# A change to a kernel

A Trainium2 kernel in raw Bass. Each change is traced through the code before it is run; then its result is given, and at the end why.

## The inputs

From the reference program:

~~~python
kernel_name = 'mk_cond_seq_d4_seqx_r4_7df1fe'
~~~

The reference program's inputs, by name, type and shape:

~~~text
x: float32 [4, 512, 512]
itok_B_17_1546: int32 [4]
itok_B_1_2: int32 [4]
_lenS: int32 [4]
L0_cond_Wq: float32 [512, 512]
L0_cond_Wk: float32 [512, 512]
L0_cond_Wv: float32 [512, 512]
L0_cond_Wp: float32 [512, 512]
L0_cond_bp: float32 [512]
L0_cond_cW1: float32 [512, 2048]
L0_cond_cb1: float32 [2048]
L0_cond_cW2: float32 [2048, 512]
L0_cond_cb2: float32 [512]
L0_cond_mW1: float32 [1024, 2048]
L0_cond_mb1: float32 [2048]
L0_cond_mW2: float32 [2048, 512]
L0_cond_mb2: float32 [512]
L1_cond_W_down: float32 [3, 512, 256]
L1_cond_b_down: float32 [3, 256]
L1_cond_W_up: float32 [3, 256, 512]
L1_cond_b_up: float32 [3, 512]
L1_cond_gamma: float32 [3, 512]
L1_cond_beta: float32 [3, 512]
L2_cond_Wq: float32 [512, 512]
L2_cond_Wk: float32 [512, 512]
L2_cond_Wv: float32 [512, 512]
L2_cond_Wp: float32 [512, 512]
L2_cond_bp: float32 [512]
L2_cond_cW1: float32 [512, 2048]
L2_cond_cb1: float32 [2048]
L2_cond_cW2: float32 [2048, 512]
L2_cond_cb2: float32 [512]
L2_cond_mW1: float32 [1024, 2048]
L2_cond_mb1: float32 [2048]
L2_cond_mW2: float32 [2048, 512]
L2_cond_mb2: float32 [512]
L3_cond_W_down: float32 [3, 512, 256]
L3_cond_b_down: float32 [3, 256]
L3_cond_W_up: float32 [3, 256, 512]
L3_cond_b_up: float32 [3, 512]
L3_cond_ln_w: float32 [3, 512]
L3_cond_ln_b: float32 [3, 512]
~~~

## The kernel

This version passes the check below. Parts that the changes do not touch are left out, as marked.

~~~python
from contextlib import ExitStack
import numpy as np
import concourse.bass as bass
from concourse import mybir
F32, F32R, I32 = mybir.dt.float32, mybir.dt.float32r, mybir.dt.int32
ACT, ALU, AX = mybir.ActivationFunctionType, mybir.AluOpType, mybir.AxisListType
P = 128
D = 512
T = 512
KT = D // P
HID = 2048
HC = 256
MC = HC // P
CH = HID // HC
BATCHES, GROUP, LAYERS, ROLES = 4, 2, 2, 3
ROUNDS = LAYERS * BATCHES // GROUP
EPS = 1e-5
SCALE = float(D) ** -0.5
PIECE = 1024
BLK = 256
STAGE_BLOCKS = 7
A11, A12, S1, S2, A22, S3, S4 = range(7)
UP_AT = {A11: 0, A12: 1, S1: 2, S2: 3, S3: 4, A22: 5, S4: 6}
DOWN_AT = {A11: 0, S1: 1, S2: 2, A12: 3, S3: 4, A22: 5, S4: 6}
PARTS = {"A": ((0, 4), (4, 3)), "C": ((0, 4), (4, 3)), "D": ((0, 3), (3, 4))}
# ... lines 26 to 29 left out
FOLDS = 2 * LAYERS
N_FOLD = 4 * FOLDS
SLOTS = 2 * CH
LASTS = (CH - 1, SLOTS - 1)
M_Y0, M_V0, M_S0, M_Y1, M_V1, M_T0, M_S1 = range(0, 28, KT)
M_O0, M_T1, M_O1 = (28, 29, 34, 35), 30, (36, 37, 38, 39)
M_ATT = 40
S_Y0, S_V0, S_Y1, S_V1, S_P0, S_P1 = range(0, 24, KT)
S_ATT = 24
Q1, Q5, Q6, Q2, Q7, Q4, Q3 = range(7)
PRODUCTS = 7
WEIGHT = {Q1: A11, Q2: A12, Q5: S1, Q6: S2, Q4: A22, Q7: S3, Q3: S4}
# ... lines 42 to 50 left out
RING_GROUP = {("A", 0): 0, ("C", 0): 4, ("A", 1): 8, ("C", 1): 11, ("D", 0): 11, ("D", 1): 14}
RING_D = 14
RING = 18
def ring_of(part):
    at = {}
    for q, block in WEIGHT.items():
        pos = (DOWN_AT if part == "D" else UP_AT)[block]
        for group, (first, n) in enumerate(PARTS[part]):
            if first <= pos < first + n:
                at[q] = RING_GROUP[part, group] + pos - first
    return at
RING_A, RING_C, RING_DQ = ring_of("A"), ring_of("C"), ring_of("D")
# ... lines 63 to 77 left out
ATT_BUILDS = 10
ATT_T = {T1: 1, T3: 2, T2: 3, T4: 4}
# ... lines 80 to 85 left out
def seven(n):
    return CH <= n < SLOTS - 1
def amid(n):
    return CH < n < SLOTS - 1
def counts(per_slot):
    before, total = [], 0
    for n in range(SLOTS):
        before.append(total)
        total += per_slot(n)
    return before, total
# ... lines 96 to 100 left out
ROUND_HSUMS = len(HID_SUMS) * (SLOTS - 1 - CH)
# ... lines 102 to 104 left out
def weight_stream():
    ops, pieces = [], []
    def plain(r, name, at):
        pieces.append(((r, name), at))
        ops.append((r, name))
    def staged_up(r, n):
        pieces.append(((r, "A", n), n % 2 if n < CH else 0))
        if n >= CH:
            pieces.append(((r, "C", n), 1))
    def up(r, n, group):
        if group == 0:
            staged_up(r, n)
        for part in "A" if n < CH else "AC":
            ops.append((r, part, n, group))
    def down(r, n):
        pieces.append(((r, "D", n), 2))
        ops.append((r, "D", n))
    def seven_down(r, n, group):
        if group == 0:
            pieces.append(((r, "D", n), 2))
        ops.append((r, "D", n, group))
# ... lines 126 to 128 left out
    for r in range(ROUNDS):
# ... lines 130 to 141 left out
        for n in range(CH + 1, SLOTS):
            seven_down(r, n - 1, 0)
            ops.append((r, "A", n, 1))
            seven_down(r, n - 1, 1)
            ops.append((r, "C", n, 1))
            if n + 1 < SLOTS:
                up(r, n + 1, 0)
        adapter_down(r)
        down(r, SLOTS - 1)
# ... lines 151 to 157 left out
W_AT = {key: N_FOLD + n + 1 for n, key in enumerate(OPS)}
# ... lines 159 to 161 left out
    LAST_OP[op_key[:3]] = W_AT[op_key]
STAGE_NTH, STAGE_FREE = {}, {}
stage_held, stage_loads = [[], [], []], [0, 0, 0]
for piece_key, stage_at in PIECES:
    stage_loads[stage_at] += 1
# ... lines 167 to 186 stand in the diff
        cursor = [1152]
        def place(name, shape, dt=F32, at=None):
            size = 4
            for n in shape[1:]:
                size *= n
            if at is None:
                at = cursor[0]
                cursor[0] = (at + size + 31) // 32 * 32
            return nc.alloc_sbuf_tensor_at(name, shape, dt, offset=at)
        def sem(name):
            return ctx.enter_context(nc.semaphore(name))
# ... lines 198 to 209 left out
        stage = [place(f"stage{n}", [P, STAGE_BLOCKS, BLK]) for n in range(3)]
        fold_staging = place("fold_staging", [P, 4, PIECE], F32, at=stage_at)
        xs = place("xs", [P, GROUP, KT, T])
        ring = place("ring", [P, 2, RING * BLK], F32R)
# ... lines 214 to 216 left out
        vec = place("vec", [P, LAYERS, NVEC])
        avec = place("avec", [P, LAYERS * BATCHES, NAVEC])
        cbias = place("cbias", [P, LAYERS * BATCHES, KT])
# ... lines 220 to 227 left out
        nmax = place("nmax", [P, GROUP * KT])
        rsum = place("rsum", [P, GROUP * KT])
        rinv = place("rinv", [P, GROUP * KT])
        bank = [ctx.enter_context(nc.psum_tensor(f"bank{i}", [P, 512], F32)) for i in range(4)]
        pair = [ctx.enter_context(nc.psum_tensor(f"bank{i}{i + 1}", [P, 2, 512], F32)) for i in (4, 6)]
# ... lines 233 to 239 stand in the diff
        x_in, x_early, x_res, x_kept = (sem(n) for n in ("x_in", "x_early", "x_res", "x_kept"))
        small_in, role_in, avec_in = sem("small_in"), sem("role_in"), sem("avec_in")
        const_ready, iota_ready, code_ready, hot_ready, cbias_ready = (
            sem(n) for n in ("const_ready", "iota_ready", "code_ready", "hot_ready", "cbias_ready"))
        att_done, at_hi, at_lo = sem("att_done"), sem("at_hi"), sem("at_lo")
        smax_done, nmax_ready, exp_done, rinv_done, p_ready = (
            sem(n) for n in ("smax_done", "nmax_ready", "exp_done", "rinv_done", "p_ready"))
        x_hi, x_lo = sem("x_hi"), sem("x_lo")
        attn_f, attn_t, attn_hi, attn_lo = (sem(n) for n in ("attn_f", "attn_t", "attn_hi", "attn_lo"))
        cms_t, cms_hi, cms_lo = (sem(n) for n in ("cms_t", "cms_hi", "cms_lo"))
        prod_done, down_done, snapped, combined, gelu_done, h_hi, h_lo, added = (
            sem(n) for n in ("prod_done", "down_done", "snapped", "combined", "gelu_done", "h_hi", "h_lo", "added"))
        hid_sum = sem("hid_sum")
        res_added = [sem(f"res_added{b}") for b in range(GROUP)]
        z_ready, z_hi, z_lo = (sem(n) for n in ("z_ready", "z_hi", "z_lo"))
        ada_done, ada_raw, ada_hi, ada_lo, ada_added = (
            sem(n) for n in ("ada_done", "ada_raw", "ada_hi", "ada_lo", "ada_added"))
        sum_step, ls_hi_ready, ls_lo_ready, stat_done, centred, squared, std_ready, rstd_ready, scaled, x_final = (
            sem(n) for n in ("sum_step", "ls_hi_ready", "ls_lo_ready", "stat_done", "centred", "squared",
                             "std_ready", "rstd_ready", "scaled", "x_final"))
        out_done = sem("out_done")
# ... lines 261 to 274 left out
        def block_hi(t, block, j=0, n=2):
            return t[:, HI_AT[block] + j:HI_AT[block] + j + n, :]
        def block_lo(t, block, j=0, n=2):
            return t[:, LO_AT[block] + j:LO_AT[block] + j + n, :]
# ... lines 279 to 288 left out
        def staged(key):
            first, n = PARTS[key[1]][key[3]] if len(key) == 4 else (0, 4)
            return stage[STAGE_OF[key[:3]]][:, first:first + n, :]
        def ring_part(key, h):
            if len(key) == 4:
                at, n = RING_GROUP[key[1], key[3]], PARTS[key[1]][key[3]][1]
            else:
                at, n = RING_D if key[1] == "D" else PLAIN_RING[key[1]], 4
# ... lines 297 to 308 stand in the diff
            return r * ROUND_DOWNS + DOWN_BEFORE[n] + DOWN_ORDER[n + 1 in LASTS].index(q) + 1
        def added_at(r, n, b, m):
            return seven_down_at(r, n, LAST_DRAIN[b, m // 2 * 2]) if seven(n) else plain_down_at(r, n, b, m)
        def down_at(r, n, b):
            return plain_down_at(r, n, b, KT - 1)
        def down_end(r, n):
            return r * ROUND_DOWNS + DOWN_BEFORE[n] + (PRODUCTS if seven(n) else GROUP * KT)
        def prod_at(r, n, q):
            return r * ROUND_PRODUCTS + PROD_BEFORE[n] + UP_ORDER[amid(n)].index(q) + 1
        def plain_at(r, tile):
            return r * ROUND_PRODUCTS + PLAIN_DONE[tile]
        def prod8_at(r, part, q):
            return r * ROUND_PRODUCTS + PROD_BEFORE[CH] + PRODUCTS * part + ORDER8[part].index(q) + 1
# ... lines 322 to 327 left out
        def hidden_at(r, n, tile):
            return r * ROUND_HIDDEN + HID_BEFORE[n] + split_order(n).index(tile) + 1
        def operand_at(r, n, blk):
            return r * ROUND_HIDDEN + HID_BEFORE[n] + HID_SPLIT.index(blk) + 1
# ... lines 332 to 335 left out
        def hsum_at(r, n, blk):
            return r * ROUND_HSUMS + len(HID_SUMS) * (n - CH) + HID_SUMS.index(blk) + 1
        def gelu_at(r, n, tile):
            order = (0, 1, 2, 3) if n == 0 else (0, 2, 3, 1) if amid(n) or n == CH else (0, 3, 1, 2)
            return (r * SLOTS + n) * 4 + order.index(tile) + 1
        block = ctx.enter_context(nc.Block())
        @block.sync
        def _(sp):
            def load(key, src):
# ... lines 345 to 356 stand in the diff
                    sp.wait_ge(fold_out[w], layer * 16 + 16)
# ... lines 358 to 370 stand in the diff
                role = sp.value_load(role_sb[0:1, (r % 2) * GROUP + b:(r % 2) * GROUP + b + 1], min_val=0, max_val=ROLES - 1)
                src = ada_w[bass.ds(((r // 2) * ROLES + role) * 2 + q, 1), :, :].rearrange("a p n -> (a p) n")
                load((r, "du"[q] + str(b)), src)
            def keep_x(r):
                to = x_mid[r] if r < 2 else out[r - 2]
                done = x_kept if r < 2 else out_done
                for n in range(GROUP * KT):
                    sp.wait_ge(x_final, r * GROUP * KT + n + 1)
                    sp.dma_start(to[:, n // KT, n % KT, :], xs[:, n // KT, n % KT, :]).then_inc(done, 16)
            for q in range(N_FOLD):
                if q >= 4:
                    sp.wait_ge(w_lo, q - 3)
                sp.dma_start(fold_staging[:, q % 4, :], fold_w[q - q % 4 + FOLD_ORDER[q % 4]]).then_inc(fold_in[q % 4], 16)
            sp.wait_ge(role_in, 16)
# ... lines 385 to 391 stand in the diff
                    if r - 1 < 2:
                        sp.wait_ge(x_kept, 16 * GROUP * KT * r)
                    else:
# ... lines 395 to 400 stand in the diff
                        load_ada(r, 0, 0)
                        load_ada(r, 1, 0)
                    if n >= CH:
                        load_down(r, n)
                    if CH <= n + 1 < SLOTS:
                        load_up(r, n + 1, "C")
# ... lines 407 to 410 left out
                if r + 1 < ROUNDS:
                    sp.wait_ge(prod_done, prod_at(r, SLOTS - 1, Q3))
                    sp.dma_start(pc[:, :, :, :], x_t[1] if r == 0 else x_mid[r - 1]).then_inc(x_early, 16)
                    load_attend(r + 1)
            keep_x(ROUNDS - 1)
            sp.wait_ge(out_done, 16 * 2 * GROUP * KT)
        @block.gpsimd
        def _(pool):
            pool.memset(ident[:, :], 0.0).then_inc(iota_ready, 1)
            pool.memset(mean_f[:, :], 1.0 / D)
# ... lines 421 to 426 left out
            pool.dma_start(vec[:, :, :], vecs).then_inc(small_in, 16)
            pool.dma_start(code_i[:, :], codes.to_broadcast((P, BATCHES))).then_inc(small_in, 16)
            pool.wait_ge(role_in, 16)
            for n in range(BATCHES):
                role = pool.value_load(role_sb[0:1, n:n + 1], min_val=0, max_val=ROLES - 1)
# ... lines 432 to 453 stand in the diff
                    pool.wait_ge(h_lo, operand_at(r, n, B11))
                    pool.tensor_tensor(raw[:, 0, :], raw[:, 0, :], raw[:, 2, :], ALU.subtract).then_inc(hid_sum, 1)
                elif blk == T3:
                    pool.wait_ge(gelu_done, gelu_at(r, n, 3))
                    pool.wait_ge(hid_sum, hsum_at(r, n, T1))
                    pool.tensor_tensor(raw[:, 2, :], raw[:, 3, :], raw[:, 2, :], ALU.subtract).then_inc(hid_sum, 1)
                elif blk == T2:
                    pool.wait_ge(h_lo, operand_at(r, n, B22))
                    pool.wait_ge(hid_sum, hsum_at(r, n, T3))
                    pool.tensor_tensor(raw[:, 3, :], raw[:, 0, :], raw[:, 3, :], ALU.add).then_inc(hid_sum, 1)
# ... lines 464 to 467 left out
            def residual(r, b):
                if b == 0:
                    if r == 0:
                        pool.wait_ge(x_in, 16)
                    else:
# ... lines 473 to 481 stand in the diff
                    sum_ahead(r, n)
                residual(r, 0)
                for n in range(CH, SLOTS):
                    if n > CH:
                        hidden_sum(r, n - 1, T4)
                    else:
                        residual(r, 1)
                    sum_ahead(r, n)
                    if n < SLOTS - 1:
# ... lines 491 to 498 stand in the diff
                last = len(parts) - 1
                for n, (lh, ll, rh, rl) in enumerate(parts):
                    if ready:
                        ready(n)
                    pe.matmul(dst, lh, rh, start=start and n == 0, stop=False, skip_group_check=not start)
                    pe.matmul(dst, lh, rl, start=False, stop=False, skip_group_check=not start)
                    done = pe.matmul(dst, ll, rh, start=False, stop=n == last, skip_group_check=not start)
                if done_sem is not None:
                    done.then_inc(done_sem, 1)
            def plain_w(name, lo, hi):
                at = PLAIN_RING[name] * BLK
                return ring[:, 0, at + lo:at + hi], ring[:, 1, at + lo:at + hi]
            def fold(f):
# ... lines 512 to 514 left out
                for m in range(KT):
# ... lines 516 to 518 left out
                    for k in range(KT):
                        lh, ll = operand(0, k)
                        parts.append((lh[:, m * P:(m + 1) * P], ll[:, m * P:(m + 1) * P], *operand(1, k)))
                    tile(bank[4 * (f % 2) + m][:, :], parts, fold_done,
                         (lambda k: pe.wait_ge(w_lo, 4 * f + 2 + k // 2 * 2)) if m == 0 else None)
            def project_y(b, m, dst):
                tile(dst, [(*plain_w(f"A{k // 2}", (k % 2) * D + m * P, (k % 2) * D + (m + 1) * P),
                            half_hi(xa, b, k), half_lo(xa, b, k)) for k in range(KT)], att_done)
            def project_v(b, m, dst):
                tile(dst, [(half_hi(xa, b, k)[:, m * P:(m + 1) * P], half_lo(xa, b, k)[:, m * P:(m + 1) * P],
                            *plain_w(f"U{k // 2}", (k % 2) * D, (k % 2 + 1) * D)) for k in range(KT)], att_done)
# ... lines 530 to 547 left out
            def attend(r):
                before = r - 1
# ... lines 550 to 552 left out
                for m in range(KT):
                    if r == 0:
                        pe.wait_ge(fold_raw, 8 + m + 1)
                    else:
                        pe.wait_ge(ada_added, before * GROUP * KT + KT + m + 1)
                    project_y(0, m, bank[m][:, :])
                if r:
                    norm_stat(before, 0, (4, 5))
                pe.wait_ge(w_lo, W_AT[r, "U1"])
                for m in range(KT):
                    if r == 0:
                        pe.wait_ge(fold_raw, 12 + KT)
                    elif m >= 2:
                        pe.wait_ge(centred, before * GROUP * KT + (m - 1) * KT)
# ... lines 567 to 570 left out
                if r:
                    pe.wait_ge(at_lo, s0 + S_V0 + 2)
                    norm_stat(before, 1, (6, 7))
                pe.wait_ge(x_lo, 4 * r + 4)
                pe.wait_ge(at_lo, s0 + S_V0 + KT)
                for m in range(KT):
                    if r and m >= 2:
                        pe.wait_ge(std_ready, before * GROUP + (m - 1))
# ... lines 579 to 601 left out
            def operand(src, blocks, q):
                return [(ring[:, 0, blocks[q] * BLK + j * P:blocks[q] * BLK + (j + 1) * P],
                         ring[:, 1, blocks[q] * BLK + j * P:blocks[q] * BLK + (j + 1) * P],
                         src[:, HI_AT[OPERAND[q]] + j, :], src[:, LO_AT[OPERAND[q]] + j, :]) for j in range(2)]
            def product(r, n, q):
# ... lines 607 to 609 left out
                def operand_ready(k):
                    if n == 1 and k == 0:
                        pe.wait_ge(attn_lo, r * ATT_BUILDS + ATT_BUILT[OPERAND[q]])
                    if n > CH and k == 2 and q in (Q1, Q7 if n in LASTS else Q3):
                        pe.wait_ge(w_lo, W_AT[r, "C", n, int(q != Q1)])
                tile(bank[BANK[q]][:, :], parts, prod_done, operand_ready, start=q in FRESH)
            def up_plain(r):
                def weights(m, k):
                    at = PLAIN_RING["P"] * BLK + (2 * k + m) * P
# ... lines 619 to 621 left out
                for m in range(2):
                    tile(bank[m][:, :], [(*weights(m, 2 * half + j), xa[:, HI_AT[blk] + j, :], xa[:, LO_AT[blk] + j, :])
                                         for half, blk in enumerate((B11, B21)) for j in range(2)], prod_done)
# ... lines 625 to 631 left out
            def up_parted(r):
                n = CH
                pe.wait_ge(w_lo, W_AT[r, "A", n, 1])
# ... lines 635 to 643 left out
                pe.wait_ge(w_lo, W_AT[r, "C", n, 1])
# ... lines 645 to 647 left out
            def up(r, n, q):
                if q == Q1:
                    pe.wait_ge(w_lo, W_AT[r, "A", n, 0])
                    if n == 1:
                        pe.wait_ge(gelu_done, gelu_at(r, 0, 0))
                    elif n == CH + 1:
# ... lines 654 to 656 left out
                elif q == Q5:
                    if n == 1:
                        pe.wait_ge(gelu_done, gelu_at(r, 0, 1))
                    elif n == CH + 1:
# ... lines 661 to 663 left out
                elif q == Q6:
                    pe.wait_ge(snapped, snap_at_(r, n, COPY_P1))
                elif q in (Q7, Q3):
                    pe.wait_ge(w_lo, W_AT[r, "A", n, 1])
                    pe.wait_ge(snapped, snap_at_(r, n, COPY_U2))
                elif q == Q4:
                    pe.wait_ge(combined, comb_at(r, n, C22))
                product(r, n, q)
            def down_product(r, n, q):
                pe.wait_ge(w_lo, W_AT[r, "D", n, int(q not in (Q1, Q5, Q6))])
                pe.wait_ge(h_lo, operand_at(r, n, OPERAND[q]))
                before = {Q6: Q1, Q7: Q6, Q4: Q7, Q3: Q5, Q2: Q3}
                if q in before:
                    pe.wait_ge(added, seven_down_at(r, n, before[q]))
                elif n > CH:
# ... lines 679 to 682 left out
                two, at, tiles = pair[int(q in (Q5, Q3, Q2))], RING_DQ[q] * BLK, HID_AT[OPERAND[q]]
# ... lines 684 to 687 left out
            def down(r, n, b):
                if b == 0:
                    pe.wait_ge(w_lo, W_AT[r, "D", n])
# ... lines 691 to 693 left out
                for m in range(KT):
                    if b:
                        pe.wait_ge(added, plain_down_at(r, n, 0, m))
                    elif n == SLOTS - 1:
                        pe.wait_ge(added, seven_down_at(r, n - 1, Q4 if m < 2 else Q2))
                    elif n:
                        pe.wait_ge(added, plain_down_at(r, n - 1, 1, m))
                    tile(bank[4 + m][:, :],
                         [(ring[:, 0, (RING_D * BLK + k * D + m * P):(RING_D * BLK + k * D + (m + 1) * P)],
                           ring[:, 1, (RING_D * BLK + k * D + m * P):(RING_D * BLK + k * D + (m + 1) * P)],
# ... lines 704 to 714 left out
            def mlp(r):
                for n in range(SLOTS):
                    if n == 0:
                        up_plain(r)
                    elif n == CH:
                        up_parted(r)
                    elif n < CH:
# ... lines 722 to 733 left out
                    elif n < SLOTS - 1:
# ... lines 735 to 753 left out
            def adapt(r, between=None):
# ... lines 755 to 761 left out
                for b in range(GROUP):
                    pe.wait_ge(w_lo, W_AT[r, f"u{b}"])
                    pe.wait_ge(ada_lo, r * GROUP * MC + MC * (b + 1))
                    for m in range(KT):
                        if b == 0:
                            pe.wait_ge(added, added_at(r, SLOTS - 1, 1, m))
                        tile(bank[(4 if b == 0 else 0) + m][:, :],
                             [(*plain_w(f"u{b}", k * D + m * P, k * D + (m + 1) * P),
# ... lines 770 to 800 left out
        def _(act):
            def split_hi(key):
                piece = key[:3]
                act.wait_ge(stage_in[STAGE_OF[piece]], 16 * STAGE_NTH[piece])
                act.activation(ring_part(key, 0), staged(key), ACT.Copy).then_inc(w_hi, 1)
            def up_hi(r, n, group):
                for part in "A" if n < CH else "AC":
                    split_hi((r, part, n, group))
# ... lines 809 to 827 left out
            def attend(r):
                before, m0, layer, t0 = r - 1, r * M_ATT, r // 2, r * len(ATT_T)
                if r:
                    act.wait_ge(ada_done, before * 12 + 12)
                    split_hi((r, "U1"))
                    norm_sums(before, 0)
                plain_hi(m0 + M_Y0, lambda m: bank[m][:, :], yp_hi)
                x_split(r, 1)
                if r:
                    norm_squares(before)
                    norm_sums(before, 1)
                plain_hi(m0 + M_V0, lambda m: bank[V0_BANKS[m]][:, :], lambda m: half_hi(vc, 0, m))
                exps(r, 0, bank[0:4])
                if r:
                    norm_std(before, (6, 7))
# ... lines 843 to 848 left out
                def attn(b, m):
                    act.wait_ge(att_done, m0 + (M_O0, M_O1)[b][m] + 1)
                    act.activation(pc[:, b, m, :], bank[4 + m][:, :], ACT.Identity,
                                   bias=vec[:, layer, BP + m:BP + m + 1]).then_inc(attn_f, 1)
# ... lines 853 to 889 left out
            def slot8(r):
# ... lines 891 to 893 left out
                split_hi((r, "A", n + 1, 0))
# ... lines 895 to 898 left out
                split_hi((r, "C", n + 1, 0))
# ... lines 900 to 923 left out
            def take(r, n, q, to):
                act.wait_ge(prod_done, prod_at(r, n, q))
                act.activation(to, bank[BANK[q]][:, :], ACT.Copy).then_inc(snapped, 1)
# ... lines 927 to 940 left out
            def sum_hi(r, n, blk):
# ... lines 942 to 944 left out
                elif seven(n - 1):
# ... lines 946 to 948 left out
            def seven_slot(r, n):
                last = n in LASTS
                split_hi((r, "D", n - 1, 0))
                split_hi((r, "A", n, 1))
                act.wait_ge(down_done, down_end(r, n - 2))
                if n == CH + 1:
# ... lines 955 to 961 left out
                    split_hi((r, "D", n - 1, 1))
                else:
                    split_hi((r, "D", n - 1, 1))
# ... lines 965 to 972 left out
                split_hi((r, "C", n, 1))
# ... lines 974 to 977 left out
                if last:
# ... lines 979 to 985 left out
                    split_hi((r, "D", n))
                else:
                    operand_b_hi(r, n, B11)
                    split_hi((r, "A", n + 1, 0))
                    act.wait_ge(combined, comb_at(r, n, C12))
                    gelu(r, n, 2, raw[:, 2, :])
                    split_hi((r, "C", n + 1, 0))
# ... lines 993 to 999 left out
                if last:
# ... lines 1001 to 1006 left out
            def slot(r, n):
                first, last = n == 0, n in LASTS
                if not first:
# ... lines 1010 to 1014 left out
                if not first:
                    split_hi((r, "D", n - 1))
# ... lines 1017 to 1025 left out
                if not first:
                    act.wait_ge(down_done, down_at(r, n - 1, 0))
                hidden_hi(r, n, 0)
                if last:
                    act.wait_ge(down_done, down_at(r, n - 1, 1))
                    hidden_hi(r, n, 3)
                    split_hi((r, "D", n))
# ... lines 1033 to 1037 left out
                if last:
# ... lines 1039 to 1041 left out
            def adapt(r):
# ... lines 1043 to 1047 left out
                act.wait_ge(down_done, down_at(r, SLOTS - 1, 1))
# ... lines 1049 to 1066 left out
            def norm_squares(r):
                for n in range(GROUP * KT):
# ... lines 1069 to 1071 left out
                    elif n >= KT:
# ... lines 1073 to 1078 left out
            def fold_hi(f):
                if f >= 2:
                    act.wait_ge(fold_done, KT * (f - 1))
                for n, q in enumerate(FOLD_ORDER):
                    act.wait_ge(fold_in[n], 16 * (f + 1))
                    act.activation(fold_piece(f, q)[0], fold_stage(n), ACT.Copy).then_inc(w_hi, 1)
            def fold_copy(f):
                if f >= 2:
                    act.wait_ge(fold_out[f % 2], 16)
                for m in range(KT):
                    act.wait_ge(fold_done, KT * f + m + 1)
                    act.activation(pc[:, f % 2, m, :], bank[4 * (f % 2) + m][:, :], ACT.Copy).then_inc(fold_raw, 1)
# ... lines 1091 to 1115 stand in the diff
            fold_copy(0)
            fold_hi(2)
            fold_copy(1)
            fold_hi(3)
            act.wait_ge(x_in, 16)
            x_split(0, 0)
# ... lines 1122 to 1129 stand in the diff
            act.wait_ge(small_in, 32)
            act.wait_ge(avec_in, 16 * LAYERS * BATCHES)
            for r in range(ROUNDS):
# ... lines 1133 to 1140 stand in the diff
                    elif n < CH:
                        slot(r, n)
                    else:
                        seven_slot(r, n)
                adapt(r)
            last = (ROUNDS - 1) * GROUP * KT
            for b in range(GROUP):
                for k in range(KT):
                    act.wait_ge(centred, last + KT * b + k + 1)
                    act.activation(pc[:, b, k, :], xs[:, b, k, :], ACT.Square).then_inc(squared, 1)
                norm_std(ROUNDS - 1, (6, 7), (2, 4), (b,))
            for n in range(GROUP * KT):
                act.wait_ge(scaled, last + n + 1)
# ... lines 1154 to 1157 left out
        @block.vector
        def _(dve):
            def split_lo(key):
                dve.wait_ge(w_hi, W_AT[key])
                dve.tensor_tensor(ring_part(key, 1), staged(key), f32(ring_part(key, 0)), ALU.subtract).then_inc(w_lo, 1)
            def up_lo(r, n, group):
                for part in "A" if n < CH else "AC":
                    split_lo((r, part, n, group))
# ... lines 1166 to 1187 left out
            def x_split(r, b):
                src = xs if r == 0 else pc
                for h, k in enumerate(range(0, KT, 2)):
# ... lines 1191 to 1199 left out
            def attend(r):
                before, m0, s0, t0, f0 = r - 1, r * M_ATT, r * S_ATT, r * ATT_BUILDS, r * GROUP * KT
                step0 = r * len(ATT_T)
                if r:
                    norm_sums(before)
# ... lines 1205 to 1207 left out
                if r:
                    norm_centre(before, 0)
                    norm_centre(before, 1)
                    norm_square_sums(before)
# ... lines 1212 to 1214 left out
                if r:
                    norm_rstd(before, 0)
                split_lo((r, "P"))
                plain_lo(s0 + S_V1, lambda m: bank[m][:, :], lambda m: half_hi(vc, 1, m), lambda m: half_lo(vc, 1, m))
                if r:
                    norm_scale(before, 0)
                plain_lo(s0 + S_P0, lambda m: bank[4 + m][:, :], lambda m: ph_hi[:, m, :], lambda m: ph_lo[:, m, :])
                if r:
                    norm_rstd(before, 1)
                    norm_affine(before, 0)
                softmax(r, 1, m0 + M_S1, bank[0:4])
                if r:
                    norm_scale(before, 1)
                    norm_affine(before, 1)
# ... lines 1229 to 1257 left out
            def slot8(r):
                n = CH
                def combine8(q, to, other):
                    dve.wait_ge(prod_done, prod8_at(r, 1, q))
                    dve.tensor_tensor(to, bank[BANK8[q]][:, :], other, ALU.add).then_inc(combined, 1)
# ... lines 1263 to 1265 left out
                split_lo((r, "A", n + 1, 0))
# ... lines 1267 to 1271 left out
                split_lo((r, "C", n + 1, 0))
# ... lines 1273 to 1277 left out
            def seven_add(r, n, q):
# ... lines 1279 to 1283 left out
                elif n > CH:
# ... lines 1285 to 1288 left out
                if n == CH and q in FIRST_DRAIN:
                    for j in range(2):
                        bias = vec[:, r // 2, MB2 + m + j:MB2 + m + j + 1]
                        if minus:
                            done = dve.scalar_tensor_tensor(acc[:, j, :], acc[:, j, :], bias, src[:, j, :], ALU.add, ALU.subtract)
                        else:
                            done = dve.scalar_tensor_tensor(acc[:, j, :], src[:, j, :], bias, acc[:, j, :], ALU.add, ALU.add)
                elif minus:
                    done = dve.tensor_tensor(acc, acc, src[:, :, :], ALU.subtract)
                else:
                    done = dve.tensor_tensor(acc, src[:, :, :], acc, ALU.add)
                done.then_inc(added, 1)
            def down_add(r, n, b, m):
                dve.wait_ge(down_done, plain_down_at(r, n, b, m))
                src = bank[4 + m][:, :]
                if n == 0:
                    row = 2 * r + b
                    dve.wait_ge(attn_lo, (r + 1) * ATT_BUILDS)
                    done = dve.tensor_scalar(pc[:, b, m, :], src, cbias[:, row, m:m + 1], None, ALU.add)
                else:
                    acc = (pc if n < CH else xs)[:, b, m, :]
                    dve.wait_ge(added, added_at(r, n - 1, b, m))
                    done = dve.tensor_tensor(acc, src, acc, ALU.add)
                done.then_inc(added, 1)
            def combine(r, n, which):
                q, to = (Q7, 3) if which == C22 else (Q3, 2)
                dve.wait_ge(snapped, snap_at_(r, n, COPY_P5))
                dve.wait_ge(prod_done, prod_at(r, n, q))
                dve.wait_ge(h_lo, raw_free(r, n, to))
                if to == 3 and seven(n - 1):
                    dve.wait_ge(hid_sum, hsum_at(r, n - 1, T4))
                dve.tensor_tensor(raw[:, to, :], bank[BANK[q]][:, :], snap[:, 0, :], ALU.add).then_inc(combined, 1)
# ... lines 1321 to 1332 left out
            def seven_slot(r, n):
                last = n in LASTS
                split_lo((r, "D", n - 1, 0))
                if n > CH + 1:
                    seven_add(r, n - 2, Q2)
                split_lo((r, "A", n, 1))
                if n > CH + 1:
                    split_lo((r, "D", n - 1, 1))
# ... lines 1341 to 1344 left out
                else:
# ... lines 1346 to 1351 left out
                    split_lo((r, "D", n - 1, 1))
# ... lines 1353 to 1355 left out
                split_lo((r, "C", n, 1))
                seven_add(r, n - 1, Q3)
                if last:
# ... lines 1359 to 1366 left out
                    split_lo((r, "D", n))
# ... lines 1368 to 1371 left out
                else:
                    hidden_lo(r, n, B11)
                    split_lo((r, "A", n + 1, 0))
# ... lines 1375 to 1377 left out
                    split_lo((r, "C", n + 1, 0))
# ... lines 1379 to 1381 left out
            def slot(r, n):
                first, last = n == 0, n in LASTS
                hidden_lo(r, n - 1, 2)
                hidden_lo(r, n - 1, 3)
                split_lo((r, "D", n - 1))
# ... lines 1387 to 1392 left out
                if last:
# ... lines 1394 to 1396 left out
                    split_lo((r, "D", n))
# ... lines 1398 to 1405 left out
                if not last:
# ... lines 1407 to 1446 left out
            def adapt(r, more):
# ... lines 1448 to 1455 left out
                for b in range(GROUP):
                    for k in range(KT):
                        dve.wait_ge(ada_done, r * 12 + 4 + KT * b + k + 1)
                        dve.scalar_tensor_tensor(xs[:, b, k, :], bank[(4 if b == 0 else 0) + k][:, :],
                                                 avec[:, 2 * r + b, BU + k:BU + k + 1], xs[:, b, k, :],
                                                 ALU.add, ALU.add).then_inc(ada_added, 1)
# ... lines 1462 to 1465 left out
            def norm_sum3(r, what, b, terms, ready):
                at = r * 12 + 6 * what + 3 * b
                for n in range(3):
# ... lines 1469 to 1472 left out
                    dve.tensor_tensor(lsum[:, b, :], lsum[:, b, :] if n else terms(0), terms(n + 1),
                                      ALU.add).then_inc(sum_step, 1)
# ... lines 1475 to 1483 left out
            def norm_centre(r, b, at=None):
                dve.wait_ge(stat_done, r * 4 + (b + 1 if at is None else at))
# ... lines 1486 to 1499 left out
            def norm_affine(r, b):
                row = 2 * r + b
                for k in range(KT):
                    dve.wait_ge(scaled, r * GROUP * KT + KT * b + k + 1)
                    dve.tensor_scalar(xs[:, b, k, :], xs[:, b, k, :], avec[:, row, GA + k:GA + k + 1],
                                      avec[:, row, BE + k:BE + k + 1], ALU.mult, ALU.add).then_inc(x_final, 1)
# ... lines 1506 to 1524 left out
            for layer in range(LAYERS):
                for n in range(BATCHES):
                    dve.tensor_tensor(cbias[:, BATCHES * layer + n, :], hot[:, n, :], vec[:, layer, CB2:CB2 + KT],
                                      ALU.add).then_inc(cbias_ready, 1)
            dve.wait_ge(avec_in, 16 * LAYERS * BATCHES)
            dve.wait_ge(cbias_ready, LAYERS * BATCHES)
# ... lines 1531 to 1555 left out
def kernel(**inputs):
# ... lines 1557 to 1562 left out
    fold_w, cms_w, mod_w, vecs = [], [], [], []
# ... lines 1564 to 1591 left out
~~~

## The check

Each version is built for the chip and then run in the instruction-level simulator with its race detector on. The run must end, and the outputs must be finite and agree with the reference within bounds. A version can fail by a data race, a semaphore race, a deadlock, NaN or inf, wrong values, a read of memory that it has not written, or a refusal by the build. The simulator fills memory that was never written with NaN and refuses most reads of bytes that still belong to an earlier tile.

## Change 1, to the kernel above

~~~diff
--- before.py
+++ after.py
@@ -167,20 +167,30 @@
     STAGE_NTH[piece_key] = stage_loads[stage_at]
     STAGE_FREE[piece_key] = LAST_OP[stage_held[stage_at][-1]] if stage_held[stage_at] else N_FOLD
     stage_held[stage_at].append(piece_key)
-PREPARED = {}
+PIECES_READY = []
 for prep_n in range(1, SLOTS):
-    PREPARED[prep_n] = [("A", prep_n)]
+    PIECES_READY.append(("A", prep_n))
     if prep_n >= CH:
-        PREPARED[prep_n].append(("C", prep_n))
+        PIECES_READY.append(("C", prep_n))
         if seven(prep_n - 1):
-            PREPARED[prep_n].append(("D", prep_n - 1))
-COPIES = {"A": 4, "C": 4, "D": 4, "E": 7}
-PIECE_AT = {piece: n for n, piece in enumerate(p for ps in PREPARED.values() for p in ps if p[0] != "E")}
-AHEAD = 4
+            PIECES_READY.append(("D", prep_n - 1))
+PIECE_AT = {piece: n for n, piece in enumerate(p for p in PIECES_READY if p[0] != "E")}
+COPIES = {"A": 7, "C": 7, "D": 4, "E": 7}
+EARLY = (2, 3)
+BATCHES_READY, READY_IN = {}, {}
+for prep_layer in range(LAYERS):
+    prep_left = list(PIECES_READY)
+    for prep_n in range(-len(EARLY) if prep_layer == 0 else 0, SLOTS):
+        prep_size = EARLY[prep_n] if prep_n < 0 else 2 if prep_n < CH else 3
+        BATCHES_READY[prep_layer, prep_n], prep_left = prep_left[:prep_size], prep_left[prep_size:]
+        for piece in BATCHES_READY[prep_layer, prep_n]:
+            READY_IN[prep_layer, piece] = prep_n
+def batch_count(layer, n, per_piece):
+    return sum(per_piece(kind) for before in range(layer + 1) for kind, _ in BATCHES_READY.get((before, n), ()))
 PLAIN_RING = {"P": 4, "A0": 0, "A1": 4, "U0": 8, "U1": 14, "d0": 0, "d1": 4, "u0": 8, "u1": 14}
 def build(nc, x_t, codes, roles, fold_w, cms_w, mod_w, ada_w, vecs, avecs, out):
     folded = nc.dram_tensor("folded", (FOLDS, 2, P, PIECE), F32, kind="Internal").ap()
-    ready_w = nc.dram_tensor("ready_w", (LAYERS, len(PIECE_AT), P, STAGE_BLOCKS, BLK), F32, kind="Internal").ap()
+    ready_w = nc.dram_tensor("ready_w", (LAYERS, len(PIECE_AT), STAGE_BLOCKS, P, BLK), F32, kind="Internal").ap()
     x_mid = nc.dram_tensor("x_mid", (2, P, GROUP, KT, T), F32, kind="Internal").ap()
     ctx = ExitStack()
     with ctx:
@@ -233,7 +243,8 @@
         bank += [two[:, j, :] for two in pair for j in range(2)]
         stage_in = [sem(f"stage_in{n}") for n in range(3)]
         w_hi, w_lo = sem("w_hi"), sem("w_lo")
-        copied, summed_once, prepared = ({n: sem(f"{name}{n}") for n in PREPARED} for name in ("copied", "summed_once", "prepared"))
+        copied, summed_once, prepared = ({n: sem(f"{name}{n + len(EARLY)}") for n in range(-len(EARLY), SLOTS - 1)}
+                                         for name in ("copied", "summed_once", "prepared"))
         fold_in = [sem(f"fold_in{i}") for i in range(4)]
         fold_done, fold_raw = sem("fold_done"), sem("fold_raw")
         fold_out = [sem("fold_out0"), sem("fold_out1")]
@@ -297,12 +308,9 @@
             return ring[:, h, at * BLK:(at + n) * BLK].rearrange("p (k n) -> p k n", k=n)
         def ready_piece(layer, kind, n):
             return ready_w[layer, PIECE_AT[kind, n], :, :, :]
-        def prepared_in(r, n):
-            if r == 0 and 1 <= n and n + AHEAD < SLOTS:
-                return 0, n + AHEAD
-            if r % 2 and r // 2 + 1 < LAYERS and 1 <= n < SLOTS:
-                return r // 2 + 1, n
-            return None
+        def batch_in(r, n):
+            layer = 0 if r == 0 else r // 2 + 1 if r % 2 else LAYERS
+            return layer if BATCHES_READY.get((layer, n)) else None
         def plain_down_at(r, n, b, m):
             return r * ROUND_DOWNS + DOWN_BEFORE[n] + b * KT + m + 1
         def seven_down_at(r, n, q):
@@ -345,12 +353,38 @@
                 at = STAGE_OF[key]
                 sp.wait_ge(w_lo, STAGE_FREE[key])
                 sp.dma_start(stage[at][:, 0:4, :].rearrange("p k n -> p (k n)"), src).then_inc(stage_in[at], 16)
-            def load_ready(key, slot):
+            def load_ready(key):
                 layer, at = key[0] // 2, STAGE_OF[key]
                 to = stage[at]
+                n = READY_IN[layer, key[1:]]
                 sp.wait_ge(w_lo, STAGE_FREE[key])
-                sp.wait_ge(prepared[slot], 32 * len(PREPARED[slot]) * (layer + 1))
-                sp.dma_start(to[:, :, :], ready_piece(layer, *key[1:])).then_inc(stage_in[at], 16)
+                sp.wait_ge(prepared[n], 16 * batch_count(layer, n, lambda kind: 2))
+                sp.dma_start(to[:, :, :], ready_piece(layer, *key[1:]).rearrange("b p n -> p b n")).then_inc(stage_in[at], 16)
+            def prepare(layer, slot):
+                under = ((A11, 0, 0), (A12, 0, 1), (S4, 0, 1), (S1, 1, 0), (S3, 1, 0), (S2, 1, 1), (A22, 1, 1))
+                for kind, n in BATCHES_READY[layer, slot]:
+                    to = ready_piece(layer, kind, n)
+                    if n < CH:
+                        piece = cms_w[2 * (layer * CH + n) + (kind == "E"), :, :]
+                    else:
+                        piece = mod_w[3 * (layer * CH + n - CH) + "ACD".index(kind), :, :]
+                    if kind == "D":
+                        halves = piece.rearrange("p (k m n) -> p k m n", k=2, m=2)
+                        for first, last, m in ((A11, A12, 0), (S1, S2, 1), (S3, A22, 1)):
+                            first, last = DOWN_AT[first], DOWN_AT[last]
+                            sp.dma_start(to[first:last + 1:last - first, :, :].rearrange("b p n -> p b n"),
+                                         halves[:, :, m, :]).then_inc(copied[slot], 16)
+                        sp.dma_start(to[DOWN_AT[S4], :, :], halves[:, 1, 0, :]).then_inc(copied[slot], 16)
+                    elif kind == "E":
+                        chunks = cms_w[2 * (layer * CH + n - 1) + 1, :, :], piece
+                        for block, m, k in under:
+                            sp.dma_start(to[DOWN_AT[block], :, :].rearrange("p (k n) -> p k n", k=2),
+                                         chunks[k].rearrange("p (k m n) -> p k m n", k=2, m=2)[:, :, m, :]).then_inc(copied[slot], 16)
+                    else:
+                        halves = piece.rearrange("p (k m n) -> p k m n", k=4, m=2)
+                        for block, m, k in under:
+                            sp.dma_start(to[UP_AT[block], :, :].rearrange("p (k n) -> p k n", k=2),
+                                         halves[:, 2 * k:2 * k + 2, m, :]).then_inc(copied[slot], 16)
             def load_attend(r):
                 layer = r // 2
                 for w, names in enumerate((("A0", "A1"), ("U0", "U1"))):
@@ -358,13 +392,13 @@
                     for q, name in enumerate(names):
                         load((r, name), folded[2 * layer + w, q, :, :])
             def load_up(r, n, part="A"):
-                load_ready((r, part, n), n)
+                load_ready((r, part, n))
             def load_down(r, n):
                 layer = r // 2
                 if n < CH:
                     load((r, "D", n), cms_w[2 * (layer * CH + n) + 1, :, :])
                 elif seven(n):
-                    load_ready((r, "D", n), n + 1)
+                    load_ready((r, "D", n))
                 else:
                     load((r, "D", n), mod_w[3 * (layer * CH + n - CH) + 2, :, :])
             def load_ada(r, b, q):
@@ -385,7 +419,12 @@
             load_attend(0)
             for r in range(ROUNDS):
                 load((r, "P"), cms_w[2 * (r // 2) * CH, :, :])
+                if r == 0:
+                    sp.wait_ge(fold_out[1], 16 * LAYERS)
+                    prepare(0, -2)
                 load_up(r, 1)
+                if r == 0:
+                    prepare(0, -1)
                 load_down(r, 0)
                 if r:
                     keep_x(r - 1)
@@ -395,6 +434,8 @@
                         sp.wait_ge(out_done, 16 * GROUP * KT)
                     sp.dma_start(xs[:, :, :, :], x_t[1] if r == 1 else x_mid[r - 2]).then_inc(x_res, 16)
                 for n in range(1, SLOTS):
+                    if batch_in(r, n - 1) is not None:
+                        prepare(batch_in(r, n - 1), n - 1)
                     if n + 1 < SLOTS:
                         load_up(r, n + 1)
                     else:
@@ -432,22 +473,24 @@
                 for layer in range(LAYERS):
                     pool.dma_start(avec[:, BATCHES * layer + n, :],
                                   avecs[bass.ds(role + ROLES * layer, 1), :, :].rearrange("a p n -> (a p) n")).then_inc(avec_in, 16)
+            def rows(w, block):
+                return w[block, :, :].rearrange("(g q) n -> g (q n)", q=2048 // w.shape[2])
             def sum_once(layer, slot):
-                pool.wait_ge(copied[slot], 16 * sum(COPIES[kind] for kind, _ in PREPARED[slot]) * (layer + 1))
-                for kind, n in PREPARED[slot]:
+                pool.wait_ge(copied[slot], 16 * batch_count(layer, slot, COPIES.get))
+                for kind, n in BATCHES_READY[layer, slot]:
                     w, at = ready_piece(layer, kind, n), UP_AT if kind in ("A", "C") else DOWN_AT
                     for block, more in ((S1, A22), (S3, A11), (S4, A22)):
-                        pool.dma_start(w[:, at[block], :], w[:, at[more], :], accum_op=ALU.add).then_inc(summed_once[slot], 16)
+                        pool.dma_start(rows(w, at[block]), rows(w, at[more]), accum_op=ALU.add, max_dma_last_dim=8192).then_inc(summed_once[slot], 16)
             def sum_twice(layer, slot):
-                pool.wait_ge(summed_once[slot], 48 * len(PREPARED[slot]) * (layer + 1))
-                for kind, n in PREPARED[slot]:
+                pool.wait_ge(summed_once[slot], 16 * batch_count(layer, slot, lambda kind: 3))
+                for kind, n in BATCHES_READY[layer, slot]:
                     w, at = ready_piece(layer, kind, n), UP_AT if kind in ("A", "C") else DOWN_AT
                     for block in (S2, S4):
-                        pool.dma_start(w[:, at[block], :], w[:, at[S3], :], accum_op=ALU.add).then_inc(prepared[slot], 16)
+                        pool.dma_start(rows(w, at[block]), rows(w, at[S3]), accum_op=ALU.add, max_dma_last_dim=8192).then_inc(prepared[slot], 16)
             def sum_ahead(r, n):
                 for step, before in ((sum_twice, 2), (sum_once, 1)):
-                    if prepared_in(r, n - before):
-                        step(*prepared_in(r, n - before))
+                    if n >= before and batch_in(r, n - before) is not None:
+                        step(batch_in(r, n - before), n - before)
             def hidden_sum(r, n, blk):
                 if blk == T1:
                     pool.wait_ge(gelu_done, gelu_at(r, n, 2))
@@ -473,9 +516,8 @@
                         pool.wait_ge(x_res, 16 * r)
                 pool.wait_ge(added, added_at(r, CH - 1, b, KT - 1))
                 pool.dma_start(xs[:, b, :, :], pc[:, b, :, :], accum_op=ALU.add).then_inc(res_added[b], 16)
-            for early in range(1, AHEAD + 1):
+            for early in range(-len(EARLY), 0):
                 sum_once(0, early)
-            for early in range(1, AHEAD + 1):
                 sum_twice(0, early)
             for r in range(ROUNDS):
                 for n in range(1, CH):
@@ -491,8 +533,6 @@
                         hidden_sum(r, n, T1)
                         hidden_sum(r, n, T3)
                         hidden_sum(r, n, T2)
-                for n in (SLOTS, SLOTS + 1):
-                    sum_ahead(r, n)
         @block.tensor
         def _(pe):
             def tile(dst, parts, done_sem, ready=None, start=True):
@@ -1091,25 +1131,6 @@
                 act.wait_ge(fold_raw, KT * (f + 1))
                 act.dma_start(folded[f].rearrange("q p n -> p q n"),
                               pc[:, f % 2, :, :].rearrange("p (q k) n -> p q (k n)", q=2)).then_inc(fold_out[f % 2], 16)
-            def prepare(layer, slot):
-                for kind, n in PREPARED[slot]:
-                    to = ready_piece(layer, kind, n)
-                    if n < CH:
-                        piece = cms_w[2 * (layer * CH + n), :, :]
-                    else:
-                        piece = mod_w[3 * (layer * CH + n - CH) + "ACD".index(kind), :, :]
-                    k, at = (2, DOWN_AT) if kind == "D" else (4, UP_AT)
-                    halves = piece.rearrange("p (k m n) -> p k m n", k=k, m=2)
-                    for first in (at[S1], at[S3]):
-                        act.dma_start(to[:, first:first + 2, :].rearrange("p b (k n) -> p (b k) n", k=k // 2),
-                                      halves[:, :, 1, :]).then_inc(copied[slot], 16)
-                    if kind == "D":
-                        act.dma_start(to[:, at[A11]:at[A12] + 1:at[A12] - at[A11], :], halves[:, :, 0, :]).then_inc(copied[slot], 16)
-                    else:
-                        act.dma_start(to[:, at[A11]:at[A12] + 1, :].rearrange("p b (k n) -> p (b k) n", k=k // 2),
-                                      halves[:, :, 0, :]).then_inc(copied[slot], 16)
-                    act.dma_start(to[:, at[S4], :].rearrange("p (k n) -> p k n", k=k // 2),
-                                  halves[:, k // 2:, 0, :]).then_inc(copied[slot], 16)
             fold_hi(0)
             fold_hi(1)
             act.dma_start(xs[:, :, :, :], x_t[0]).then_inc(x_in, 16)
@@ -1122,8 +1143,6 @@
             fold_copy(2)
             for name in ("A0", "A1", "U0", "U1"):
                 split_hi((0, name))
-            for early in range(1, AHEAD + 1):
-                prepare(0, early)
             fold_copy(3)
             act.wait_ge(fold_out[0], 16 * LAYERS)
             act.wait_ge(fold_out[1], 16 * LAYERS)
@@ -1133,8 +1152,6 @@
                 attend(r)
                 slot0(r)
                 for n in range(1, SLOTS):
-                    if prepared_in(r, n):
-                        prepare(*prepared_in(r, n))
                     if n == CH:
                         cms_build(r)
                         slot8(r)
~~~

### Trace

1. Hunks in order.
 - Module tables: `PREPARED` becomes `PIECES_READY`, `BATCHES_READY`, `READY_IN` and `batch_count`; `COPIES` gives 7 for A and C, 4 for D.
 - `ready_w` changes from (…, P, 7, 256) to (…, 7, P, 256) in DRAM.
 - `copied`, `summed_once`, `prepared`: 17 each, for slots -2..14 (45 semaphores become 51).
 - `prepared_in` becomes `batch_in`.
 - SP: `load_ready` waits through `READY_IN`; `prepare` moves here from Act; there is a new wait on `fold_out[1]`, with early and per-slot calls.
 - Pool: `rows` views, new counts, early sums interleaved, trailing sums removed.
 - Act: `prepare` and its calls are removed.

2. Tables. With CH=8 and SLOTS=16, the list is A1..A7, A8, C8, then (A,C,D of n-1) for n=9..15: 30 pieces.
 - Layer 0: -2: A1 A2; -1: A3 A4 A5; 0: A6 A7; 1: A8 C8; 2: A9 C9; 3: D8 A10; 4: C10 D9; 5: A11 C11; 6: D10 A12; 7: C12 D11; 8: A13 C13 D12; 9: A14 C14 D13; 10: A15 C15 D14. All 30 are placed.
 - Layer 1: two per slot in 0..7 (16 pieces), three in 8..11 (12), and C15 D14 in slot 12.
 - `EARLY[prep_n]` with -2 and -1 gives 2 and 3.
 - The highest slot used is 12, inside the semaphore range.

3. Are the copied bytes the same blocks? For A and C the old code put m=1, k halves 0,1 into S1,S2 and into S3,A22; m=0 into A11,A12; and m=0, second half into S4. The new `under` gives A11(0,0), A12(0,1), S4(0,1), S1(1,0), S3(1,0), S2(1,1), A22(1,1): identical. Shapes are [P,2,128] on both sides. For D, `to[0:4:3]` names blocks 0 and 3, `1:3:1` names S1,S2, `4:6:1` names S3,A22, and S4 takes `halves[:, 1, 0, :]`: identical again. All seven blocks are written, so no NaN bytes remain.

4. Do the layouts agree at the readers? `load_ready` uses "b p n -> p b n" into a [P,7,256] stage. `rows` has q = 2048//256 = 8, so a contiguous [128,256] block becomes [16,2048]; source and destination use the same view, so the sum is elementwise right. The Trainium skill's DMA page gives a CCE maximum of 2048 elements on trn2, which 2048 meets. It also requires accumulate to be issued from GpSimd, and these are `pool.dma_start`. The Trainium skill does not say how `max_dma_last_dim` behaves; the printed code gives no reason for a refusal.

5. Counts. `copied[-2]` waits 16·14=224, and two A pieces post 14 DMAs. `copied[3]` (D8, A10) waits 16·11, and 4+7 are posted. `summed_once` gets 3 per piece and `prepared` 2 per piece; the waits multiply by 3 and 2. Layer 1, slot 0: `prepared[0]` waits 16·2·(2+2)=128, layer 0 having left 64. Exact.

6. DRAM order. `sum_once` follows the full copied count, `sum_twice` follows the full summed count, and the load follows the full prepared count. Each is a total over all DMAs of the slot, which is what the DMA page's rule about completion semaphores asks. Layers use separate `ready_w[layer]` bytes, so the layer 1 copies overwrite nothing still being loaded.

7. Can the early phase deadlock? SP issues `load_attend(0)`, loads P, waits `fold_out[1]` for 32, issues `prepare(0,-2)`, then `load_up(0,1)` waits `prepared[-2]`=64. Act reaches `fold_copy(3)` after the four `split_hi` calls, whose loads SP already issued. Pool does `sum_once(0,-2)`, `sum_twice(0,-2)`, then waits `copied[-1]`, which SP posts after `load_up(0,1)`. The order on both engines matches, so no cycle. The load's `STAGE_FREE` wait is w_lo progress through the start-up splits of A0, A1, U0 and U1, before attend(0), and no printed line there needs Pool past its early sums.

8. Round 0 slots. SP n=1 prepares slot 0; Pool n=1 skips step 2 through `n >= before` and sums slot 0 once; n=2 sums it twice. A6 loads at SP n=5. Middle: D10 (slot 6) loads at SP n=10, and its `sum_twice` is at Pool n=8. Tighter: A13 (slot 8) loads at SP n=12, with `sum_twice` at Pool n=10. Last: A15, D14, C15 (slot 10) load at SP n=14, with `sum_twice` at n=12.

9. Could Pool hold up SP in a ring? Pool n+1 waits `copied[n]`, posted when SP enters n+1. SP gets there after loading C(n+1), whose stage is freed by (C,n,1), a split in slot n (in slot 7 for n=8). Pool has already issued T1, T3 and T2 of n, and T4 of n precedes `sum_ahead`. So the split does not need Pool past that point. Lines of T4 are left out; its place before the sum is unchanged. For n<CH the sums need only SP, and SP n=7 prepares slot 6 before its loads. `residual(r, 1)` needs D7, loaded at SP n=7 without any Pool residual. Closed.

10. Round 1 and semaphores. Layer 1 increments of `copied[s]` come after SP's round 0 wait on `prepared[s]`, hence after Pool's layer 0 waits. The harder case: SP in round 1 waits `prepared[8]` for 96 at n=12 while Pool adds layer 1 increments from n=10. Can different increments meet that wait? Those additions are issued after Pool saw `copied[8]` of layer 1, which SP posted after itself seeing 96 in round 0. The first 96 are therefore always the layer 0 ones. The passing code has the same form: Act adds to `fold_out[0]` after seeing 16, unordered with SP's wait for 16 in `load_attend(0)`.

11. Removed tail: slots SLOTS and SLOTS+1 are not needed, since layer 1's slot 12 is summed twice at n=14. Round 2 and round 3 give layer 2, which has no batches. Round 2's A1 waits 128, reached in round 1. Removed Act DMAs carried no waits, and Act's `fold_out` waits remain.

12. Weighing: no fault was found. The riskiest access is the load of a piece while its semaphore already serves the next layer; SP's own round 0 wait in `load_ready` closes it. The remaining doubt is the `max_dma_last_dim` argument and the left-out T4 lines. The forecast is a pass.

Verdict before the run: it passes the check (chance of passing: 86 in 100).

### Result

The version passed the check.

## Why change 1 passed

A near version deadlocked:

~~~text
DeadlockException: Deadlock detected!
simulate(): machine quiescent with 60 timeline(s) still parked — deadlock:
  core 0 I-13563: parked on SemWait { wait: SyncWait { sync_type: semaphore, id: 101, ant_name: Some("stage_in1"), wait_mode: sem_ge_imm, wait_value: Some(48), wait_reg: None }, receive_overhead_ns: 8 }
  core 0 I-141: parked on SemWait { wait: SyncWait { sync_type: semaphore, id: 139, ant_name: Some("prepared0"), wait_mode: sem_ge_imm, wait_value: Some(64), wait_reg: None }, receive_overhead_ns: 0 }
[cut]
~~~

From that version to this one:

~~~diff
--- before.py
+++ after.py
@@ -517,7 +517,7 @@
                 pool.wait_ge(added, added_at(r, CH - 1, b, KT - 1))
                 pool.dma_start(xs[:, b, :, :], pc[:, b, :, :], accum_op=ALU.add).then_inc(res_added[b], 16)
-            for step in (sum_once, sum_twice):
-                for early in range(-len(EARLY), 0):
-                    step(0, early)
+            for early in range(-len(EARLY), 0):
+                sum_once(0, early)
+                sum_twice(0, early)
             for r in range(ROUNDS):
                 for n in range(1, CH):
~~~

It could most easily have broken in the start-up order between SP and Pool. SP issues `prepare(0, -2)`, then `load_up(r, 1)`, and only then `prepare(0, -1)`. The load of A1 waits `prepared[-2]` for 16·4 = 64, and those increments come only from `sum_twice(0, -2)`.

In the passing version Pool runs `sum_once(0, early)` and `sum_twice(0, early)` within each trip. All the sums of slot -2 are therefore issued before Pool waits for `copied[-1]`.

The near version ran `sum_once` for both early slots first. Pool then waits at `copied[-1]` for 16·21 = 336. SP posts those copies only after the A1 load, which is itself waiting for the `sum_twice(0, -2)` that Pool has queued behind that wait.

The message fits. The semaphore name adds `len(EARLY)`, so `prepared0` is slot -2, and the wait value is 64. The `stage_in1` wait for 48 is likely Act waiting for A1, whose stage is 1 % 2. Pool's own parked wait is not in the printed part; the code supplies it.

The deciding rule comes from the code: each engine runs its own stream in order, so a wait must not stand ahead of the work that another engine needs in order to meet it.

The trace in hindsight. The forecast was right. Step 7 decided it: it put `sum_twice(0,-2)` before the wait on `copied[-1]`, the order whose reversal hung the near version. Step 9 rested partly on left-out lines: the SP call that loads D7 is not printed, so "loaded at SP n=7" is a guess, and the T4 lines are left out too. Step 12 named a different riskiest access, but step 7 had closed the real one. The pass settles the open doubts for the simulator: `max_dma_last_dim` was accepted by the build and the left-out T4 lines caused no hang. Behaviour on a chip was not run.

To carry over. When the issue of copies moves to an engine that also waits for results computed from them, write out both engines' start-up order batch by batch, and check that no batch's final step is queued behind a wait for a later batch's copies.
